# A change to a kernel

A Trainium2 kernel in raw Bass. Each change is traced through the code before it is run; then its result is given, and at the end why.

## The inputs

From the reference program:

~~~python
kernel_name = 'mk_adj_preln_d2_adj_r2_8e2663'
~~~

The reference program's inputs, by name, type and shape:

~~~text
x: float32 [128, 128, 128]
adj: float32 [128, 128]
L0_gnn_W1: float32 [128, 128]
L0_gnn_b1: float32 [128]
L0_gnn_W2: float32 [128, 128]
L0_gnn_b2: float32 [128]
L1_gnn_Wg0: float32 [128, 128]
L1_gnn_bg0: float32 [128]
L1_gnn_Wg1: float32 [128, 128]
L1_gnn_bg1: float32 [128]
L1_gnn_Wih: float32 [4, 512, 128]
L1_gnn_Whh: float32 [4, 512, 128]
L1_gnn_bih: float32 [4, 512]
L1_gnn_bhh: float32 [4, 512]
~~~

## The kernel

This version passes the check below. Parts that the changes do not touch are left out, as marked.

~~~python
from contextlib import ExitStack
import concourse.bass as bass
from concourse import mybir
F32 = mybir.dt.float32
ALU = mybir.AluOpType
ACT = mybir.ActivationFunctionType
AX_X = mybir.AxisListType.X
N = 128
NB = 128
CB = 4
CW = CB * N
GROUP = 4
GROUPS = NB // (CB * GROUP)
SKIPS = 4
GATES = 4
EPS = 1e-5
LOAD_PARTS = 8
# ... lines 18 to 30 stand in the diff
LSTM_BATCHES = {1: 4, 2: 8, 3: 8, 4: 16}
def gates_of(step):
    return [I_, G_, F_, O_] if step > 0 else [I_, G_, O_]
def lstm_plan():
    plan, units, gates, prods = {}, 0, 0, 0
# ... lines 36 to 50 left out
def build_program(nc, x, adj, W1, b1, W2, b2, Wg0, bg0, Wg1, bg1, Wih, Whh, bih, bhh, out):
    with ExitStack() as ctx:
        def sb(name, shape):
            return ctx.enter_context(nc.sbuf_tensor(name, shape, F32))
        def sem(name):
            return ctx.enter_context(nc.semaphore(name))
        X = sb("X", [N, NB * N])
        H = sb("H", [N, NB * N])
        gate_weights = sb("gate_weights", [N, 2 * SKIPS * GATES * N])
        ident = sb("ident", [N, N + 2])
        ones = sb("ones", [N, N])
        below = sb("below", [N, N])
        adj_s = sb("adj_s", [N, N])
        adj_T = sb("adj_T", [N, N])
        U = sb("U", [N, N])
        U_T = sb("U_T", [N, N])
        w1, w2 = sb("w1", [N, N]), sb("w2", [N, N])
        wg0, wg1 = sb("wg0", [N, N]), sb("wg1", [N, N])
        bias_rows = sb("bias_rows", [20, N])
        bias_rows2 = sb("bias_rows2", [16, N])
        bias_cols = sb("bias_cols", [N, 20])
# ... lines 72 to 87 stand in the diff
            taken[0] += width
            assert taken[0] <= 12 * CW
            return work[:, taken[0] - width:taken[0]]
        lap, AX, B, Q_T, scratch = tile(), tile(N + 1), tile(), tile(), tile()
        A, x_col = AX[:, 0:N], AX[:, N:N + 1]
        next_row, Z, x_diag, e_next = tile(), tile(), tile(), tile(1)
        d_row, e_row, neg_e2 = tile(), tile(), tile()
        pivots = tile(N * SHIFTS)
        recips, shifts, counts = tile(2 * SHIFTS), tile(SHIFTS), tile(SHIFTS)
        d_less_lam, q_fwd, q_bwd, r_fwd, r_bwd = tile(), tile(), tile(), tile(), tile()
        Y, Y_T, LU, E = tile(), tile(), tile(), tile()
        pivots_v = pivots.rearrange("p (k s) -> p k s", s=SHIFTS)
        def slot(i):
            return work[:, i * CW:(i + 1) * CW]
        ln_slot = [slot(j) for j in range(GROUP)]
        slot_a = [slot(GROUP + j) for j in range(GROUP)]
        slot_b = [slot(2 * GROUP + j) for j in range(GROUP)]
# ... lines 105 to 110 left out
        N_BLOCKS = 2 * SKIPS * GATES
        bank = [ctx.enter_context(nc.psum_tensor(f"bank{i}", [N, 512], F32)) for i in range(8)]
        p_x, p_row, p_prod, p_q = (bank[i][:, 0:N] for i in range(4))
        p_norm2 = bank[2][:, N:N + 1]
        small_loaded, weights_loaded, x_loaded = sem("small_loaded"), sem("weights_loaded"), sem("x_loaded")
        stored, consts = sem("stored"), sem("consts")
        degree_psum, degree_ready, degree_root = sem("degree_psum"), sem("degree_ready"), sem("degree_root")
        inv_root_ready, inv_root_row = sem("inv_root_ready"), sem("inv_root_row")
        half_lap_ready, half_lap_T = sem("half_lap_ready"), sem("half_lap_T")
        setup_pe, setup_dve = sem("setup_pe"), sem("setup_dve")
        blocks_turned, blocks_copied = sem("blocks_turned"), sem("blocks_copied")
        dve_step = sem("dve_step")
        a_ready, x_col_ready, x_diag_ready, x_row_ready = sem("a_ready"), sem("x_col_ready"), sem("x_diag_ready"), sem("x_row_ready")
# ... lines 124 to 132 stand in the diff
        lam_ready, lam_row, e_ready, correction_psum = sem("lam_ready"), sem("lam_row"), sem("e_ready"), sem("correction_psum")
# ... lines 134 to 147 stand in the diff
            return Hv[:, bass.ds(b0, LSTM_BATCHES[p]), step:step + p * (N // p - 1) + 1:p]
        def unit(t, p):
            nb, nw = LSTM_BATCHES[p], N // p
            return t[:, 0:nb * nw].rearrange("p (b w) -> p b w", w=nw)
        block = ctx.enter_context(nc.Block())
        @block.sync
        def _(sp):
# ... lines 155 to 163 left out
            part = NB // LOAD_PARTS
# ... lines 165 to 172 left out
        WEIGHT_LOADS = 16 * 12
        @block.gpsimd
        def _(gp):
            pool = nc.gpsimd
            pool.memset(ones[:, :], 1.0).then_inc(consts, 1)
            pool.memset(tiny_col, 1e-30).then_inc(consts, 1)
            pool.memset(eps_col, EPS).then_inc(consts, 1)
            pool.memset(ident[:, :], 0.0).then_inc(consts, 1)
# ... lines 181 to 189 stand in the diff
                               base=0, pattern=[[-1, N]], channel_multiplier=1).then_inc(consts, 1)
            gp.wait_ge(ln1_done, NB)
            gp.wait_ge(vectors_ready, 1)
            for j in range(GROUP):
                pool.tensor_copy(ln_slot[j], H[:, j * CW:(j + 1) * CW]).then_inc(ln_slot_ready, 1)
            with gp.Fori(1, GROUPS) as g:
# ... lines 196 to 201 left out
            with gp.Fori(1, NB // CB // 2) as c:
                for j in range(2):
                    gp.wait_ge(h_turned, c * 2 + (j - 1))
                    pool.tensor_copy(ln_slot[j], H[:, bass.ds(c * (2 * CW) + j * CW, CW)]).then_inc(h_copied, 1)
        @block.scalar
        def _(act):
# ... lines 208 to 264 stand in the diff
                    def gates(a, s):
                        u, g, _ = unit_offsets(a, s)
                        act.wait_ge(h_ready, it * L['units'] + (L['units0'] + u - 1 + H_AHEAD))
                        for n, gi in enumerate(gates_of(s)):
                            act.wait_ge(gate_psum, it * L['gates'] + (L['gates0'] + g + n + 1))
                            c = (p - 1) * GATES + GATE_BLOCK[gi]
                            A_.activation(unit(gate_slot[a][gi], p), unit(bank[4 * a + gi], p), GATE_FUNC[gi],
                                          bias=bias_cols[:, c:c + 1]).then_inc(gate_ready, 1)
# ... lines 273 to 285 left out
                                tanh_c(a, s)
        @block.tensor
        def _(pe):
            T = nc.tensor
# ... lines 290 to 301 stand in the diff
            pe.wait_ge(setup_dve, 2)
            mm(bank[6][:, 0:N], b2_col.to_broadcast([N, N]), ident[:, 0:N]).then_inc(setup_pe, 1)
            mm(bank[7][:, 0:N], bg1_col.to_broadcast([N, N]), ident[:, 0:N]).then_inc(setup_pe, 1)
            pe.wait_ge(setup_dve, 3)
            mm(bank[4][:, 0:N], ones[:, :], adj_T[:, :]).then_inc(setup_pe, 1)
            pe.wait_ge(setup_dve, 6)
            for m in range(N_BLOCKS):
                if m >= 16:
# ... lines 310 to 329 stand in the diff
            mm(p_row, Q_T, Y).then_inc(qy_psum, 1)
            mm(p_prod, Y, Q_T).then_inc(qy_psum, 1)
            with pe.Fori(0, REFINEMENTS) as r:
                pe.wait_ge(u_ready, r + 1)
                pe.wait_ge(ut_ready, r + 1)
                mm(p_row, lap, U[:, :]).then_inc(lu_psum, 1)
                mm(p_x, U[:, :], U[:, :]).then_inc(gram_psum, 1)
                pe.wait_ge(lu_ready, r + 1)
                mm(p_prod, U[:, :], LU).then_inc(rayleigh_psum, 1)
                pe.wait_ge(lam_ready, r + 1)
                mm(p_q, small[:, 3:4].to_broadcast([N, N]), ident[:, 0:N]).then_inc(lam_row, 1)
                pe.wait_ge(e_ready, r + 1)
                mm(p_x, U_T[:, :], E).then_inc(correction_psum, 1)
# ... lines 343 to 356 stand in the diff
                for j in range(GROUP):
                    pe.wait_ge(agg_ready, nth(j))
                    mm(bank[4 + j][:, :], w1[:, :], slot_a[j]).then_inc(hidden_psum, 1)
                for j in range(GROUP):
                    pe.wait_ge(hidden_ready, nth(j))
                    per_batch(bank[j], slot_b[j], w2[:, :]).then_inc(mlp_psum, 1)
# ... lines 363 to 373 stand in the diff
                    per_batch(bank[j], slot_b[j], wg1[:, :]).then_inc(g1_psum, 1)
# ... lines 375 to 381 stand in the diff
                with pe.Fori(0, L['iters']) as it:
                    for s in range(p):
                        for a in range(2):
                            u, g, _ = unit_offsets(a, s)
# ... lines 386 to 390 left out
                            for gi in gates_of(s):
# ... lines 392 to 394 left out
                                dst = unit(bank[4 * a + gi], p)
                                last = mm(dst, w_in, windows(p, it * (2 * nb) + a * nb, s), stop=(s == 0))
# ... lines 397 to 413 left out
        def _(dve):
            V = nc.vector
            done = [0]
            def then(ins):
                done[0] += 1
                ins.then_inc(dve_step, 1)
                dve.wait_ge(dve_step, done[0])
            def c(i):
                return small[:, i:i + 1]
            def stt(dst, in0, scalar, in1, op0, op1):
                return V.scalar_tensor_tensor(dst, in0, scalar, in1, op0, op1)
# ... lines 425 to 431 stand in the diff
            then(V.tensor_tensor(c(2), c(0), c(1), ALU.subtract))
            then(V.tensor_tensor(c(0), c(2), bank[0][:, 0:1], ALU.add))
            then(V.tensor_scalar(c(1), c(0), 0.0, None, ALU.is_gt))
            then(stt(c(2), c(1), -1.0, c(0), ALU.mult, ALU.add))
# ... lines 436 to 442 left out
            then(stt(scratch, ident[:, 0:N], c(0), adj_s[:, :], ALU.mult, ALU.subtract))
            dve.wait_ge(inv_root_row, 1)
            then(V.tensor_tensor(Z, scratch, p_row, ALU.mult))
            dve.wait_ge(inv_root_ready, 1)
            V.tensor_scalar(B, Z, c(6), 0.5, ALU.mult, ALU.mult).then_inc(half_lap_ready, 1)
# ... lines 448 to 474 stand in the diff
                    step[0] += 1
# ... lines 476 to 516 stand in the diff
                assert step[0] == OPS
            with dve.Fori(0, PLAIN_STEPS) as k:
                reflect(k, False)
            dve.wait_ge(x_loaded, 16 * LOAD_PARTS)
            with dve.Fori(PLAIN_STEPS, STEPS) as k:
                reflect(k, True)
            done[0] = before + STEPS * OPS
# ... lines 524 to 543 stand in the diff
            then(V.tensor_reduce(c(22), scratch, AX_X, ALU.max))
            then(V.tensor_reduce(c(23), d_row, AX_X, ALU.min))
            then(V.tensor_reduce(c(24), d_row, AX_X, ALU.max))
            low, cell, width, below_count, tmp = c(25), c(26), c(27), c(28), c(29)
# ... lines 548 to 562 stand in the diff
                V.tensor_tensor(pivots_v[:, HALF:N, :], d_row[:, HALF:N].unsqueeze(2).to_broadcast([N, HALF, SHIFTS]),
                                all_shifts, ALU.subtract).then_inc(bwd_pivot, 1)
# ... lines 565 to 572 stand in the diff
                        ALU.mult, ALU.add).then_inc(fwd_pivot, 1)
                    dve.wait_ge(bwd_recip, ps * (HALF - 1) + k)
                    stt(pivots_v[:, q, :], recips[:, SHIFTS:2 * SHIFTS], neg_e2[:, q:q + 1], pivots_v[:, q, :],
# ... lines 576 to 593 stand in the diff
            V.tensor_copy(q_fwd[:, 0:1], d_less_lam[:, 0:1]).then_inc(fwd_pivot, 1)
            V.tensor_copy(q_bwd[:, N - 1:N], d_less_lam[:, N - 1:N]).then_inc(bwd_pivot, 1)
            pivots0, recips0 = PASSES * HALF, PASSES * (HALF - 1)
# ... lines 597 to 604 stand in the diff
                    ALU.mult, ALU.add).then_inc(fwd_pivot, 1)
                dve.wait_ge(bwd_recip, recips0 + k)
                stt(q_bwd[:, q:q + 1], r_bwd[:, q + 1:q + 2], neg_e2[:, q:q + 1], d_less_lam[:, q:q + 1],
                    ALU.mult, ALU.add).then_inc(bwd_pivot, 1)
            dve.wait_ge(fwd_pivot, pivots0 + N)
# ... lines 610 to 666 left out
            with dve.Fori(0, REFINEMENTS) as r:
# ... lines 668 to 697 left out
                V.tensor_tensor(U[:, :], U[:, :], p_x, ALU.add).then_inc(u_ready, 1)
                V.tensor_tensor(U_T[:, :], U_T[:, :], p_row, ALU.add).then_inc(ut_ready, 1)
                assert step[0] == REFINE_OPS
            done[0] = refine0 + REFINEMENTS * REFINE_OPS
            dve.wait_ge(ut_ready, REFINEMENTS + 1)
# ... lines 703 to 769 stand in the diff
                with dve.Fori(0, L['iters']) as it:
                    def cell_state(a, s_):
                        u, g, pr = unit_offsets(a, s_)
                        gates0 = L['gates0'] + GATES_AHEAD + g
# ... lines 774 to 824 left out
~~~

## The check

Each version is built for the chip and then run in the instruction-level simulator with its race detector on. The run must end, and the outputs must be finite and agree with the reference within bounds. A version can fail by a data race, a semaphore race, a deadlock, NaN or inf, wrong values, a read of memory that it has not written, or a refusal by the build. The simulator fills memory that was never written with NaN and refuses most reads of bytes that still belong to an earlier tile.

## Change 1, to the kernel above

~~~diff
--- before.py
+++ after.py
@@ -18,13 +18,15 @@
 STEPS = N - 2
 LN_PER_STEP = 2
 PLAIN_STEPS = STEPS - NB // LN_PER_STEP
-SHIFTS = 16
-PASSES = 5
+SHIFTS = 24
+LOCAL_PASSES = 2
+PASSES = 1 + LOCAL_PASSES
 HALF = N // 2
 REFINEMENTS = 3
 CLOSE = 2e-6
 DEFLATED = 3.4e-7
 BIG = 1e18
+TINY = 1e-30
 GATE_BLOCK = (0, 2, 1, 3)
 GATE_FUNC = (ACT.Sigmoid, ACT.Tanh, ACT.Sigmoid, ACT.Sigmoid)
 I_, G_, F_, O_ = range(4)
@@ -72,16 +74,15 @@
         b1_col, b2_col, bg0_col, bg1_col = (bias_cols[:, i:i + 1] for i in range(16, 20))
         b2_row, bg1_row = sb("b2_row", [N, N]), sb("bg1_row", [N, N])
         bg0_term = sb("bg0_term", [N, N])
-        ln1_stats = sb("ln1_stats", [N, 6 * NB])
-        ln1_mean, ln1_tmp = sb("ln1_mean", [N, NB]), sb("ln1_tmp", [N, NB])
-        ln1_scale, ln1_shift = sb("ln1_scale", [N, NB]), sb("ln1_shift", [N, NB])
-        ln2_stats = sb("ln2_stats", [N, GROUP * 6 * CB])
-        ln2 = sb("ln2", [N, GROUP * 6 * CB])
+        ln_stats = sb("ln_stats", [N, 6 * NB])
+        ln_mean2, ln_var = sb("ln_mean2", [N, NB]), sb("ln_var", [N, NB])
+        ln_scale, ln_shift = sb("ln_scale", [N, NB]), sb("ln_shift", [N, NB])
         small = sb("small", [N, 32])
         sign_tmp = sb("sign_tmp", [N, 64])
         const_cols = sb("const_cols", [N, 4])
         tiny_col, eps_col, row_index = (const_cols[:, i:i + 1] for i in range(3))
         shift_index = sb("shift_index", [N, SHIFTS])
+        col_index = sb("col_index", [N, N])
         work = sb("work", [N, 12 * CW])
         taken = [0]
         def tile(width=N):
@@ -124,9 +125,11 @@
         e_next_ready, next_row_psum, next_row_ready = sem("e_next_ready"), sem("next_row_psum"), sem("next_row_ready")
         prod_ready, norm_ready, v_ready, tv_ready = sem("prod_ready"), sem("norm_ready"), sem("v_ready"), sem("tv_ready")
         bv_ready, vq_ready, q_ready = sem("bv_ready"), sem("vq_ready"), sem("q_ready")
-        ln1_var_ready, ln1_std_ready, ln1_scales, ln1_done = sem("ln1_var_ready"), sem("ln1_std_ready"), sem("ln1_scales"), sem("ln1_done")
+        ln_var_ready, ln_std_ready, ln_scales, ln1_done = sem("ln_var_ready"), sem("ln_std_ready"), sem("ln_scales"), sem("ln1_done")
+        alpha_ready, index_sum_ready, index_ready = sem("alpha_ready"), sem("index_sum_ready"), sem("index_ready")
         tri_ready, tri_rows = sem("tri_ready"), sem("tri_rows")
         fwd_pivot, bwd_pivot, fwd_recip, bwd_recip = sem("fwd_pivot"), sem("bwd_pivot"), sem("fwd_recip"), sem("bwd_recip")
+        fwd_nonzero, bwd_nonzero = sem("fwd_nonzero"), sem("bwd_nonzero")
         y_norm2, y_norm, y_ready, y_turned, y_copied = sem("y_norm2"), sem("y_norm"), sem("y_ready"), sem("y_turned"), sem("y_copied")
         qy_psum, u_ready, ut_ready = sem("qy_psum"), sem("u_ready"), sem("ut_ready")
         lu_psum, lu_ready, gram_psum, rayleigh_psum = sem("lu_psum"), sem("lu_ready"), sem("gram_psum"), sem("rayleigh_psum")
@@ -134,14 +137,14 @@
         signed_ready, signed_turned, vectors_ready = sem("signed_ready"), sem("signed_turned"), sem("vectors_ready")
         ln_slot_ready, agg_psum, agg_ready = sem("ln_slot_ready"), sem("agg_psum"), sem("agg_ready")
         hidden_psum, hidden_ready, mlp_psum, mlp_ready = sem("hidden_psum"), sem("hidden_ready"), sem("mlp_psum"), sem("mlp_ready")
-        back_psum, x1_ready, var_ready, std_ready = sem("back_psum"), sem("x1_ready"), sem("var_ready"), sem("std_ready")
-        scales_ready, ln2_ready = sem("scales_ready"), sem("ln2_ready")
+        back_psum, x1_ready, ln2_ready = sem("back_psum"), sem("x1_ready"), sem("ln2_ready")
+        stats_ready = sem("stats_ready")
         z_psum, z_ready, g0_psum, g0_biased, g0_ready = sem("z_psum"), sem("z_ready"), sem("g0_psum"), sem("g0_biased"), sem("g0_ready")
         g1_psum, g1_ready, mix_psum, state_ready = sem("g1_psum"), sem("g1_ready"), sem("mix_psum"), sem("state_ready")
         gate_psum, gate_ready, c_ready, tanh_ready = sem("gate_psum"), sem("gate_ready"), sem("c_ready"), sem("tanh_ready")
         h_ready, cell_prod = sem("h_ready"), sem("cell_prod")
         h_copied, h_turned, result_ready = sem("h_copied"), sem("h_turned"), sem("result_ready")
-        GATES_AHEAD, H_AHEAD = 8, 2
+        GATES_AHEAD, H_AHEAD, STATES_AHEAD = 8, 2, GROUP
         def rows4(a):
             return a.rearrange("p (b d) -> p b d", d=N)
         def windows(p, b0, step):
@@ -181,9 +184,11 @@
             pool.memset(below[:, :], 1.0).then_inc(consts, 1)
             pool.iota(shift_index[:, :], [[1, SHIFTS]], base=1, channel_multiplier=0,
                       allow_small_or_imprecise_dtypes=True).then_inc(consts, 1)
+            pool.iota(col_index[:, :], [[1, N]], base=0, channel_multiplier=0,
+                      allow_small_or_imprecise_dtypes=True).then_inc(consts, 1)
             pool.iota(row_index, [[0, 1]], base=0, channel_multiplier=1,
                       allow_small_or_imprecise_dtypes=True).then_inc(consts, 1)
-            gp.wait_ge(consts, 7)
+            gp.wait_ge(consts, 8)
             pool.affine_select(out=ident[:, 0:N], in_=ident[:, 0:N], compare_op=ALU.not_equal, fill=1.0,
                                base=0, pattern=[[-1, N]], channel_multiplier=1).then_inc(consts, 1)
             pool.affine_select(out=below[:, :], in_=below[:, :], compare_op=ALU.is_gt, fill=0.0,
@@ -208,57 +213,62 @@
             A_ = nc.scalar
             act.wait_ge(degree_ready, 1)
             A_.activation(small[:, 4:5], small[:, 3:4], ACT.Sqrt).then_inc(degree_root, 1)
-            act.wait_ge(consts, 9)
+            act.wait_ge(consts, 10)
             A_.copy(e_next, ident[:, 1:2]).then_inc(e_next_ready, 1)
             with act.Fori(0, STEPS) as k:
-                act.wait_ge(next_row_psum, k + 1)
-                A_.copy(next_row, p_row).then_inc(next_row_ready, 1)
                 act.wait_ge(prod_ready, k + 1)
                 A_.activation(small[:, 10:11], p_norm2, ACT.Sqrt, bias=tiny_col).then_inc(norm_ready, 1)
+                act.wait_ge(alpha_ready, k + 1)
+                A_.copy(next_row, p_row).then_inc(next_row_ready, 1)
                 A_.copy(e_next, ident[:, bass.ds(k + 2, 1)]).then_inc(e_next_ready, 1)
-            act.wait_ge(ln1_var_ready, 1)
-            A_.activation(ln1_tmp[:, :], ln1_tmp[:, :], ACT.Sqrt, bias=eps_col, scale=1.0 / N).then_inc(ln1_std_ready, 1)
-            act.wait_ge(ln1_scales, 2)
-            act.wait_ge(blocks_turned, N_BLOCKS)
+            def ln_std():
+                A_.activation(ln_var[:, :], ln_var[:, :], ACT.Sqrt, bias=eps_col, scale=1.0 / N).then_inc(ln_std_ready, 1)
+            act.wait_ge(ln_var_ready, 1)
+            ln_std()
+            for m in range(N_BLOCKS // 4):
+                act.wait_ge(blocks_turned, 4 * (m + 1))
+                A_.copy(gate_weights[:, m * 512:(m + 1) * 512], bank[4 + m % 4][:, :]).then_inc(blocks_copied, 1)
+            act.wait_ge(ln_scales, 2)
             with act.Fori(0, NB) as b:
                 A_.activation(H[:, bass.ds(b * N, N)], X[:, bass.ds(b * N, N)], ACT.Relu,
-                              bias=ln1_shift[:, bass.ds(b, 1)], scale=ln1_scale[:, bass.ds(b, 1)]).then_inc(ln1_done, 1)
+                              bias=ln_shift[:, bass.ds(b, 1)], scale=ln_scale[:, bass.ds(b, 1)]).then_inc(ln1_done, 1)
             act.wait_ge(y_norm2, 1)
             A_.activation(small[:, 31:32], small[:, 30:31], ACT.Sqrt).then_inc(y_norm, 1)
             A_.copy(sign_tmp[:, 63:64], small[:, 30:31]).then_inc(gate_ready, GATES_AHEAD)
+            A_.copy(sign_tmp[:, 62:63], small[:, 30:31]).then_inc(state_ready, STATES_AHEAD)
             act.wait_ge(vectors_ready, 1)
             with act.Fori(0, GROUPS) as g:
-                def nth(j):
-                    return g * GROUP + (j + 1)
-                for j in range(GROUP):
-                    act.wait_ge(agg_psum, nth(j))
+                for j in range(GROUP):
+                    act.wait_ge(agg_psum, g * GROUP + (j + 1))
                     A_.copy(slot_a[j], bank[j][:, :]).then_inc(agg_ready, 1)
                 for j in range(GROUP):
-                    act.wait_ge(hidden_psum, nth(j))
+                    act.wait_ge(hidden_psum, g * GROUP + (j + 1))
                     A_.activation(slot_b[j], bank[4 + j][:, :], ACT.Relu, bias=b1_col).then_inc(hidden_ready, 1)
-                def normalise(j):
-                    act.wait_ge(scales_ready, g * (2 * GROUP) + 2 * (j + 1))
-                    o = 6 * CB * j
-                    for b in range(CB):
-                        last = A_.activation(slot_b[j][:, b * N:(b + 1) * N],
-                                             X[:, bass.ds(g * (GROUP * CW) + (j * CW + b * N), N)], ACT.Relu,
-                                             bias=ln2[:, o + 5 * CB + b:o + 5 * CB + b + 1],
-                                             scale=ln2[:, o + 4 * CB + b:o + 4 * CB + b + 1])
-                    last.then_inc(ln2_ready, 1)
-                for j in range(GROUP):
-                    o = 6 * CB * j
-                    act.wait_ge(var_ready, nth(j))
-                    A_.activation(ln2[:, o + 3 * CB:o + 4 * CB], ln2[:, o + 2 * CB:o + 3 * CB], ACT.Sqrt,
-                                  bias=eps_col, scale=1.0 / N).then_inc(std_ready, 1)
-                    if j:
-                        normalise(j - 1)
-                normalise(GROUP - 1)
-                for j in range(GROUP):
-                    act.wait_ge(g0_biased, nth(j))
+            act.wait_ge(ln_var_ready, 2)
+            ln_std()
+            act.wait_ge(ln_scales, 4)
+            def normalise(g, j):
+                for b in range(CB):
+                    at = g * (GROUP * CB) + (j * CB + b)
+                    last = A_.activation(ln_slot[j][:, b * N:(b + 1) * N], X[:, bass.ds(at * N, N)], ACT.Relu,
+                                         bias=ln_shift[:, bass.ds(at, 1)], scale=ln_scale[:, bass.ds(at, 1)])
+                last.then_inc(ln2_ready, 1)
+            def second_layer(g, more):
+                for j in range(GROUP):
+                    act.wait_ge(g0_biased, g * GROUP + (j + 1))
                     A_.activation(slot_b[j], slot_b[j], ACT.Relu).then_inc(g0_ready, 1)
-                for j in range(GROUP):
-                    act.wait_ge(mix_psum, nth(j))
+                if more:
+                    for j in range(GROUP):
+                        act.wait_ge(z_psum, g * GROUP + (j + 1))
+                        normalise(g + 1, j)
+                for j in range(GROUP):
+                    act.wait_ge(mix_psum, g * GROUP + (j + 1))
                     A_.activation(H[:, bass.ds(g * (GROUP * CW) + j * CW, CW)], bank[4 + j][:, :], ACT.Relu).then_inc(state_ready, 1)
+            for j in range(GROUP):
+                normalise(0, j)
+            with act.Fori(0, GROUPS - 1) as g:
+                second_layer(g, True)
+            second_layer(GROUPS - 1, False)
             for p in range(1, SKIPS + 1):
                 L = PLAN[p]
                 with act.Fori(0, L['iters']) as it:
@@ -290,12 +300,26 @@
             def mm(dst, lhsT, rhs, **kw):
                 return T.matmul(dst, lhsT, rhs, start=kw.get("start", True), stop=kw.get("stop", True))
             pe.wait_ge(small_loaded, 16)
-            pe.wait_ge(consts, 9)
+            pe.wait_ge(consts, 10)
             mm(bank[0][:, 0:1], adj_s[:, :], ones[:, 0:1]).then_inc(degree_psum, 1)
             pe.wait_ge(inv_root_ready, 1)
             mm(p_row, small[:, 6:7].to_broadcast([N, N]), ident[:, 0:N]).then_inc(inv_root_row, 1)
             pe.wait_ge(half_lap_ready, 1)
             T.transpose(p_x, B, ident[:, 0:N]).then_inc(half_lap_T, 1)
+            with pe.Fori(0, STEPS) as k:
+                pe.wait_ge(e_next_ready, k + 1)
+                pe.wait_ge(a_ready, k + 1)
+                mm(p_row, e_next.to_broadcast([N, N]), A).then_inc(next_row_psum, 1)
+                pe.wait_ge(x_col_ready, k + 1)
+                mm(bank[2][:, 0:N + 1], x_col.to_broadcast([N, N]), AX).then_inc(prod_ready, 1)
+                pe.wait_ge(x_diag_ready, k + 1)
+                mm(p_x, ones[:, :], x_diag).then_inc(x_row_ready, 1)
+                pe.wait_ge(v_ready, k + 1)
+                pe.wait_ge(q_ready, k + 1)
+                mm(p_q, small[:, 14:15].to_broadcast([N, N]), Q_T).then_inc(vq_ready, 1)
+            pe.wait_ge(tri_ready, 2)
+            mm(p_x, ones[:, :], x_diag).then_inc(tri_rows, 1)
+            mm(p_row, ones[:, :], Z).then_inc(tri_rows, 1)
             pe.wait_ge(setup_dve, 1)
             T.transpose(bank[4][:, 0:20], bias_rows[:, :], ident[0:20, 0:20]).then_inc(setup_pe, 1)
             T.transpose(bank[5][:, 0:N], adj_s[:, :], ident[:, 0:N]).then_inc(setup_pe, 1)
@@ -310,20 +334,8 @@
                     pe.wait_ge(blocks_copied, m // 4 - 3)
                 T.transpose(bank[4 + m // 4 % 4][:, (m % 4) * N:(m % 4 + 1) * N], staged_weights[:, m, :],
                             ident[:, 0:N]).then_inc(blocks_turned, 1)
-            with pe.Fori(0, STEPS) as k:
-                pe.wait_ge(e_next_ready, k + 1)
-                pe.wait_ge(a_ready, k + 1)
-                mm(p_row, e_next.to_broadcast([N, N]), A).then_inc(next_row_psum, 1)
-                pe.wait_ge(x_col_ready, k + 1)
-                mm(bank[2][:, 0:N + 1], x_col.to_broadcast([N, N]), AX).then_inc(prod_ready, 1)
-                pe.wait_ge(x_diag_ready, k + 1)
-                mm(p_x, ones[:, :], x_diag).then_inc(x_row_ready, 1)
-                pe.wait_ge(v_ready, k + 1)
-                pe.wait_ge(q_ready, k + 1)
-                mm(p_q, small[:, 14:15].to_broadcast([N, N]), Q_T).then_inc(vq_ready, 1)
-            pe.wait_ge(tri_ready, 2)
-            mm(p_x, ones[:, :], x_diag).then_inc(tri_rows, 1)
-            mm(p_row, ones[:, :], Z).then_inc(tri_rows, 1)
+            pe.wait_ge(index_sum_ready, 1)
+            mm(bank[2][:, 0:1], B, ones[:, 0:1]).then_inc(index_ready, 1)
             pe.wait_ge(y_ready, 1)
             T.transpose(p_x, Y_T, ident[:, 0:N]).then_inc(y_turned, 1)
             pe.wait_ge(y_copied, 1)
@@ -343,14 +355,14 @@
                 mm(p_row, E, U_T[:, :]).then_inc(correction_psum, 1)
             pe.wait_ge(signed_ready, 1)
             T.transpose(p_x, U_T[:, :], ident[:, 0:N]).then_inc(signed_turned, 1)
+            def per_batch(dst, src, rhs):
+                for b in range(CB):
+                    last = mm(dst[:, b * N:(b + 1) * N], src[:, b * N:(b + 1) * N], rhs)
+                return last
             pe.wait_ge(vectors_ready, 1)
             with pe.Fori(0, GROUPS) as g:
                 def nth(j):
                     return g * GROUP + (j + 1)
-                def per_batch(dst, src, rhs):
-                    for b in range(CB):
-                        last = mm(dst[:, b * N:(b + 1) * N], src[:, b * N:(b + 1) * N], rhs)
-                    return last
                 for j in range(GROUP):
                     pe.wait_ge(ln_slot_ready, nth(j))
                     per_batch(bank[j], ln_slot[j], U[:, :]).then_inc(agg_psum, 1)
@@ -363,11 +375,15 @@
                 for j in range(GROUP):
                     pe.wait_ge(mlp_ready, nth(j))
                     mm(bank[4 + j][:, :], U_T[:, :], slot_a[j]).then_inc(back_psum, 1)
+            with pe.Fori(0, GROUPS) as g:
+                def nth(j):
+                    return g * GROUP + (j + 1)
                 for j in range(GROUP):
                     pe.wait_ge(ln2_ready, nth(j))
-                    per_batch(bank[j], slot_b[j], adj_T[:, :]).then_inc(z_psum, 1)
+                    per_batch(bank[j], ln_slot[j], adj_T[:, :]).then_inc(z_psum, 1)
                 for j in range(GROUP):
                     pe.wait_ge(z_ready, nth(j))
+                    pe.wait_ge(state_ready, g * GROUP + (j + 1 - GROUP + STATES_AHEAD))
                     mm(bank[4 + j][:, :], wg0[:, :], slot_a[j]).then_inc(g0_psum, 1)
                 for j in range(GROUP):
                     pe.wait_ge(g0_ready, nth(j))
@@ -375,7 +391,7 @@
                 for j in range(GROUP):
                     pe.wait_ge(g1_ready, nth(j))
                     per_batch(bank[4 + j], slot_a[j], adj_T[:, :]).then_inc(mix_psum, 1)
-            pe.wait_ge(state_ready, GROUPS * GROUP)
+            pe.wait_ge(state_ready, GROUPS * GROUP + STATES_AHEAD)
             for p in range(1, SKIPS + 1):
                 L, nb = PLAN[p], LSTM_BATCHES[p]
                 pe.wait_ge(h_ready, L['units0'] + H_AHEAD)
@@ -425,7 +441,7 @@
             def diagonal(dst, src):
                 return V.tensor_tensor_reduce(scratch, src, ident[:, 0:N], 1.0, 0.0, ALU.mult, ALU.add, dst)
             dve.wait_ge(small_loaded, 16)
-            dve.wait_ge(consts, 9)
+            dve.wait_ge(consts, 10)
             dve.wait_ge(degree_psum, 1)
             then(V.tensor_reduce(c(0), adj_s[:, :], AX_X, ALU.add))
             then(diagonal(c(1), adj_s[:, :]))
@@ -448,27 +464,14 @@
             dve.wait_ge(half_lap_T, 1)
             dve.wait_ge(half_lap_ready, 1)
             then(V.tensor_tensor(lap, B, p_x, ALU.add))
-            dve.wait_ge(weights_loaded, WEIGHT_LOADS)
-            V.tensor_tensor(bias_rows[0:16, :], bias_rows[0:16, :], bias_rows2[:, :], ALU.add).then_inc(setup_dve, 1)
-            dve.wait_ge(setup_pe, 1)
-            V.tensor_copy(bias_cols[:, :], bank[4][:, 0:20]).then_inc(setup_dve, 1)
-            dve.wait_ge(setup_pe, 2)
-            V.tensor_copy(adj_T[:, :], bank[5][:, 0:N]).then_inc(setup_dve, 1)
-            dve.wait_ge(setup_pe, 4)
-            V.tensor_copy(b2_row[:, :], bank[6][:, 0:N]).then_inc(setup_dve, 1)
-            V.tensor_copy(bg1_row[:, :], bank[7][:, 0:N]).then_inc(setup_dve, 1)
-            dve.wait_ge(setup_pe, 5)
-            dve.wait_ge(setup_dve, 2)
-            V.tensor_scalar(bg0_term[:, :], bank[4][:, 0:N], bg0_col, None, ALU.mult).then_inc(setup_dve, 1)
-            for m in range(N_BLOCKS // 4):
-                dve.wait_ge(blocks_turned, 4 * (m + 1))
-                V.tensor_copy(gate_weights[:, m * 512:(m + 1) * 512], bank[4 + m % 4][:, :]).then_inc(blocks_copied, 1)
-            V.memset(c(32 - 1), 0.0).then_inc(h_ready, H_AHEAD)
+            V.memset(c(31), 0.0).then_inc(h_ready, H_AHEAD)
             V.tensor_copy(A, lap).then_inc(a_ready, 1)
+            V.tensor_tensor(x_col, lap[:, 0:1], below[:, 0:1], ALU.mult).then_inc(x_col_ready, 1)
             V.tensor_copy(Q_T, ident[:, 0:N]).then_inc(q_ready, 1)
-            before, OPS = done[0], 11
-            sgn, absa, sigma, nonzero, v_col = c(11), c(12), c(10), c(13), c(14)
-            alpha, beta, den, rden, ntau, tv_col, bv = c(15), c(16), c(17), c(18), c(19), c(20), c(21)
+            before, OPS = done[0], 12
+            sgn, neg_abs, sigma, nonzero, v_col = c(11), c(12), c(10), c(13), c(14)
+            alpha, beta, nden, rden, ntau, tv_col, bv = c(15), c(16), c(17), c(18), c(19), c(20), c(21)
+            next_v, next_b = c(8), c(9)
             def reflect(k, with_stats):
                 step = [0]
                 def ops(ins):
@@ -476,41 +479,44 @@
                     ins.then_inc(dve_step, 1)
                 def after(n):
                     dve.wait_ge(dve_step, k * OPS + (before + n))
-                dve.wait_ge(a_ready, k + 1)
-                V.tensor_tensor(x_col, A[:, bass.ds(k, 1)], below[:, bass.ds(k, 1)], ALU.mult).then_inc(x_col_ready, 1)
                 dve.wait_ge(x_col_ready, k + 1)
                 V.tensor_scalar(x_diag, ident[:, 0:N], x_col, None, ALU.mult).then_inc(x_diag_ready, 1)
                 if with_stats:
                     for i in range(LN_PER_STEP):
                         b = k * LN_PER_STEP + (i - PLAIN_STEPS * LN_PER_STEP)
-                        V.bn_stats(ln1_stats[:, bass.ds(b * 6, 6)], X[:, bass.ds(b * N, N)])
-                dve.wait_ge(next_row_ready, k + 1)
-                ops(V.tensor_copy(alpha, next_row[:, bass.ds(k, 1)]))
-                after(1)
+                        V.bn_stats(ln_stats[:, bass.ds(b * 6, 6)], X[:, bass.ds(b * N, N)])
+                dve.wait_ge(next_row_psum, k + 1)
+                V.tensor_copy(alpha, p_row[:, bass.ds(k, 1)]).then_inc(alpha_ready, 1)
+                dve.wait_ge(alpha_ready, k + 1)
+                ops(stt(neg_abs, alpha, -1.0, alpha, ALU.mult, ALU.min))
                 ops(V.tensor_scalar(sgn, alpha, 0.0, 2.0, ALU.is_ge, ALU.mult))
-                ops(stt(absa, alpha, -1.0, alpha, ALU.mult, ALU.max))
+                after(2)
+                dve.wait_ge(norm_ready, k + 1)
+                ops(stt(nden, neg_abs, sigma, sigma, ALU.subtract, ALU.mult))
+                ops(stt(beta, sgn, -1.0, sigma, ALU.add, ALU.mult))
+                ops(stt(nonzero, neg_abs, neg_abs, p_norm2, ALU.mult, ALU.is_lt))
                 after(3)
-                dve.wait_ge(norm_ready, k + 1)
-                ops(stt(beta, sgn, -1.0, sigma, ALU.add, ALU.mult))
-                ops(stt(den, sigma, absa, sigma, ALU.add, ALU.mult))
-                ops(stt(nonzero, absa, absa, p_norm2, ALU.mult, ALU.is_lt))
+                ops(V.reciprocal(rden, nden))
                 after(4)
                 stt(v_col, ident[:, bass.ds(k + 1, 1)], beta, x_col, ALU.mult, ALU.add).then_inc(v_ready, 1)
+                dve.wait_ge(next_row_ready, k + 1)
+                ops(stt(Z, next_row, beta, p_prod, ALU.mult, ALU.add))
+                after(6)
+                dve.wait_ge(v_ready, k + 1)
+                stt(tv_col, v_col, rden, nonzero, ALU.mult, ALU.mult).then_inc(tv_ready, 1)
+                ops(V.tensor_tensor(ntau, rden, nonzero, ALU.mult))
                 dve.wait_ge(x_row_ready, k + 1)
                 ops(V.tensor_tensor(p_x[:, bass.ds(k + 1, 1)], alpha, beta, ALU.add))
-                after(5)
-                ops(V.reciprocal(rden, den))
-                ops(stt(Z, next_row, beta, p_prod, ALU.mult, ALU.add))
-                after(8)
-                ops(stt(ntau, rden, -1.0, nonzero, ALU.mult, ALU.mult))
-                after(10)
-                dve.wait_ge(v_ready, k + 1)
-                V.tensor_tensor(tv_col, v_col, ntau, ALU.mult).then_inc(tv_ready, 1)
+                after(7)
                 dve.wait_ge(tv_ready, k + 1)
                 ops(stt(B, Z, tv_col, A, ALU.mult, ALU.add))
-                after(11)
+                ops(stt(next_v, alpha, beta, below[:, bass.ds(k + 1, 1)], ALU.add, ALU.mult))
+                after(10)
                 V.tensor_tensor_reduce(scratch, B, p_x, ntau, 0.0, ALU.mult, ALU.add, bv).then_inc(bv_ready, 1)
+                ops(V.tensor_tensor(next_b, B[:, bass.ds(k + 1, 1)], below[:, bass.ds(k + 1, 1)], ALU.mult))
+                after(12)
                 dve.wait_ge(bv_ready, k + 1)
+                stt(x_col, next_v, bv, next_b, ALU.mult, ALU.add).then_inc(x_col_ready, 1)
                 stt(A, p_x, bv, B, ALU.mult, ALU.add).then_inc(a_ready, 1)
                 dve.wait_ge(vq_ready, k + 1)
                 stt(Q_T, p_q, tv_col, Q_T, ALU.mult, ALU.add).then_inc(q_ready, 1)
@@ -524,20 +530,36 @@
             dve.wait_ge(a_ready, STEPS + 1)
             V.tensor_tensor(x_diag, ident[:, 0:N], A, ALU.mult).then_inc(tri_ready, 1)
             V.tensor_tensor(Z, ident[:, 1:N + 1], A, ALU.mult).then_inc(tri_ready, 1)
-            def half(i):
-                return ln1_stats[:, i:6 * (NB - 1) + i + 1:6]
-            then(V.tensor_tensor(ln1_tmp[:, :], half(1), half(4), ALU.subtract))
-            then(stt(ln1_tmp[:, :], ln1_tmp[:, :], N / 4.0, ln1_tmp[:, :], ALU.mult, ALU.mult))
-            then(V.tensor_tensor(ln1_tmp[:, :], ln1_tmp[:, :], half(2), ALU.add))
-            then(V.tensor_tensor(ln1_mean[:, :], half(1), half(4), ALU.add))
-            V.tensor_tensor(ln1_tmp[:, :], ln1_tmp[:, :], half(5), ALU.add).then_inc(ln1_var_ready, 1)
+            def ln_variance():
+                def half(i):
+                    return ln_stats[:, i:6 * (NB - 1) + i + 1:6]
+                then(V.tensor_tensor(ln_var[:, :], half(1), half(4), ALU.subtract))
+                then(stt(ln_var[:, :], ln_var[:, :], N / 4.0, ln_var[:, :], ALU.mult, ALU.mult))
+                then(V.tensor_tensor(ln_var[:, :], ln_var[:, :], half(2), ALU.add))
+                then(V.tensor_tensor(ln_mean2[:, :], half(1), half(4), ALU.add))
+                V.tensor_tensor(ln_var[:, :], ln_var[:, :], half(5), ALU.add).then_inc(ln_var_ready, 1)
+            def ln_factors(n):
+                dve.wait_ge(ln_std_ready, n)
+                V.reciprocal(ln_scale[:, :], ln_var[:, :]).then_inc(ln_scales, 1)
+                dve.wait_ge(ln_scales, 2 * n - 1)
+                stt(ln_shift[:, :], ln_mean2[:, :], -0.5, ln_scale[:, :], ALU.mult, ALU.mult).then_inc(ln_scales, 1)
+            ln_variance()
             dve.wait_ge(tri_rows, 2)
             then(V.tensor_copy(d_row, p_x))
             then(V.tensor_copy(e_row, p_row))
-            dve.wait_ge(ln1_std_ready, 1)
-            V.reciprocal(ln1_scale[:, :], ln1_tmp[:, :]).then_inc(ln1_scales, 1)
-            dve.wait_ge(ln1_scales, 1)
-            stt(ln1_shift[:, :], ln1_mean[:, :], -0.5, ln1_scale[:, :], ALU.mult, ALU.mult).then_inc(ln1_scales, 1)
+            ln_factors(1)
+            dve.wait_ge(weights_loaded, WEIGHT_LOADS)
+            V.tensor_tensor(bias_rows[0:16, :], bias_rows[0:16, :], bias_rows2[:, :], ALU.add).then_inc(setup_dve, 1)
+            dve.wait_ge(setup_pe, 1)
+            V.tensor_copy(bias_cols[:, :], bank[4][:, 0:20]).then_inc(setup_dve, 1)
+            dve.wait_ge(setup_pe, 2)
+            V.tensor_copy(adj_T[:, :], bank[5][:, 0:N]).then_inc(setup_dve, 1)
+            dve.wait_ge(setup_pe, 4)
+            V.tensor_copy(b2_row[:, :], bank[6][:, 0:N]).then_inc(setup_dve, 1)
+            V.tensor_copy(bg1_row[:, :], bank[7][:, 0:N]).then_inc(setup_dve, 1)
+            dve.wait_ge(setup_pe, 5)
+            dve.wait_ge(setup_dve, 2)
+            V.tensor_scalar(bg0_term[:, :], bank[4][:, 0:N], bg0_col, None, ALU.mult).then_inc(setup_dve, 1)
             then(stt(scratch, e_row, -1.0, e_row, ALU.mult, ALU.mult))
             then(V.tensor_scalar(neg_e2, scratch, 1e-30, None, ALU.subtract))
             then(stt(scratch, e_row, -1.0, e_row, ALU.mult, ALU.max))
@@ -548,15 +570,9 @@
             then(stt(low, c(22), -2.0001, c(23), ALU.mult, ALU.add))
             then(stt(tmp, c(22), 2.0001, c(24), ALU.mult, ALU.add))
             then(V.tensor_tensor(width, tmp, low, ALU.subtract))
-            pass0, PASS_OPS = done[0], 11
-            with dve.Fori(0, PASSES) as ps:
-                step = [0]
-                def then_pass(ins):
-                    step[0] += 1
-                    ins.then_inc(dve_step, 1)
-                    dve.wait_ge(dve_step, ps * PASS_OPS + (pass0 + step[0]))
-                then_pass(V.tensor_scalar(cell, width, 1.0 / (SHIFTS + 1), None, ALU.mult))
-                then_pass(V.tensor_scalar(shifts, shift_index[:, :], cell, low, ALU.mult, ALU.add))
+            def nonzero_pivot(pivot):
+                return V.tensor_scalar(pivot, pivot, TINY, None, ALU.add)
+            def count_negative(ps, go):
                 all_shifts = shifts.unsqueeze(1).to_broadcast([N, HALF, SHIFTS])
                 V.tensor_tensor(pivots_v[:, 0:HALF, :], d_row[:, 0:HALF].unsqueeze(2).to_broadcast([N, HALF, SHIFTS]),
                                 all_shifts, ALU.subtract).then_inc(fwd_pivot, 1)
@@ -565,8 +581,12 @@
                 for k in range(1, HALF):
                     q = N - 1 - k
                     dve.wait_ge(fwd_pivot, ps * HALF + k)
+                    nonzero_pivot(pivots_v[:, k - 1, :]).then_inc(fwd_nonzero, 1)
+                    dve.wait_ge(bwd_pivot, ps * HALF + k)
+                    nonzero_pivot(pivots_v[:, q + 1, :]).then_inc(bwd_nonzero, 1)
+                    dve.wait_ge(fwd_nonzero, ps * (HALF - 1) + k)
                     V.reciprocal(recips[:, 0:SHIFTS], pivots_v[:, k - 1, :]).then_inc(fwd_recip, 1)
-                    dve.wait_ge(bwd_pivot, ps * HALF + k)
+                    dve.wait_ge(bwd_nonzero, ps * (HALF - 1) + k)
                     V.reciprocal(recips[:, SHIFTS:2 * SHIFTS], pivots_v[:, q + 1, :]).then_inc(bwd_recip, 1)
                     dve.wait_ge(fwd_recip, ps * (HALF - 1) + k)
                     stt(pivots_v[:, k, :], recips[:, 0:SHIFTS], neg_e2[:, k - 1:k], pivots_v[:, k, :],
@@ -576,18 +596,42 @@
                         ALU.mult, ALU.add).then_inc(bwd_pivot, 1)
                 dve.wait_ge(fwd_pivot, ps * HALF + HALF)
                 dve.wait_ge(bwd_pivot, ps * HALF + HALF)
-                then_pass(V.reciprocal(recips[:, 0:SHIFTS], pivots_v[:, HALF - 1, :]))
-                then_pass(stt(pivots_v[:, HALF, :], recips[:, 0:SHIFTS], neg_e2[:, HALF - 1:HALF], pivots_v[:, HALF, :],
-                              ALU.mult, ALU.add))
-                then_pass(V.tensor_scalar(pivots, pivots, 0.0, None, ALU.is_lt))
-                then_pass(V.tensor_reduce(counts, pivots.rearrange("p (k s) -> p s k", s=SHIFTS), AX_X, ALU.add))
+                go(nonzero_pivot(pivots_v[:, HALF - 1, :]))
+                go(V.reciprocal(recips[:, 0:SHIFTS], pivots_v[:, HALF - 1, :]))
+                go(stt(pivots_v[:, HALF, :], recips[:, 0:SHIFTS], neg_e2[:, HALF - 1:HALF], pivots_v[:, HALF, :],
+                       ALU.mult, ALU.add))
+                go(V.tensor_scalar(pivots, pivots, 0.0, None, ALU.is_lt))
+                go(V.tensor_reduce(counts, pivots.rearrange("p (k s) -> p s k", s=SHIFTS), AX_X, ALU.add))
+            then(V.tensor_scalar(cell, width, 1.0 / (N * SHIFTS), None, ALU.mult))
+            then(V.tensor_scalar(width, cell, float(SHIFTS), None, ALU.mult))
+            then(V.tensor_scalar(tmp, row_index, width, low, ALU.mult, ALU.add))
+            then(V.tensor_scalar(shifts, shift_index[:, :], cell, tmp, ALU.mult, ALU.add))
+            count_negative(0, then)
+            then(V.tensor_tensor(pivots.rearrange("p (s j) -> p s j", s=SHIFTS),
+                                 col_index[:, :].unsqueeze(1).to_broadcast([N, SHIFTS, N]),
+                                 counts.unsqueeze(2).to_broadcast([N, SHIFTS, N]), ALU.is_ge))
+            V.tensor_reduce(B, pivots.rearrange("p (s j) -> p j s", s=SHIFTS), AX_X, ALU.add).then_inc(index_sum_ready, 1)
+            dve.wait_ge(index_ready, 1)
+            then(stt(tmp, bank[2][:, 0:1], cell, low, ALU.mult, ALU.add))
+            then(V.tensor_copy(low, tmp))
+            then(V.tensor_copy(width, cell))
+            pass0, PASS_OPS = done[0], 12
+            with dve.Fori(1, PASSES) as ps:
+                step = [0]
+                def then_pass(ins):
+                    step[0] += 1
+                    ins.then_inc(dve_step, 1)
+                    dve.wait_ge(dve_step, ps * PASS_OPS + (pass0 - PASS_OPS + step[0]))
+                then_pass(V.tensor_scalar(cell, width, 1.0 / (SHIFTS + 1), None, ALU.mult))
+                then_pass(V.tensor_scalar(shifts, shift_index[:, :], cell, low, ALU.mult, ALU.add))
+                count_negative(ps, then_pass)
                 then_pass(V.tensor_scalar(shifts, counts, row_index, None, ALU.is_le))
                 then_pass(V.tensor_reduce(below_count, shifts, AX_X, ALU.add))
                 then_pass(stt(tmp, below_count, cell, low, ALU.mult, ALU.add))
                 then_pass(V.tensor_copy(low, tmp))
                 then_pass(V.tensor_copy(width, cell))
                 assert step[0] == PASS_OPS
-            done[0] = pass0 + PASSES * PASS_OPS
+            done[0] = pass0 + LOCAL_PASSES * PASS_OPS
             lam = c(28)
             then(stt(lam, width, 0.5, low, ALU.mult, ALU.add))
             then(V.tensor_scalar(d_less_lam, d_row, lam, None, ALU.subtract))
@@ -597,8 +641,12 @@
             for k in range(1, N):
                 q = N - 1 - k
                 dve.wait_ge(fwd_pivot, pivots0 + k)
+                nonzero_pivot(q_fwd[:, k - 1:k]).then_inc(fwd_nonzero, 1)
+                dve.wait_ge(bwd_pivot, pivots0 + k)
+                nonzero_pivot(q_bwd[:, q + 1:q + 2]).then_inc(bwd_nonzero, 1)
+                dve.wait_ge(fwd_nonzero, recips0 + k)
                 V.reciprocal(r_fwd[:, k - 1:k], q_fwd[:, k - 1:k]).then_inc(fwd_recip, 1)
-                dve.wait_ge(bwd_pivot, pivots0 + k)
+                dve.wait_ge(bwd_nonzero, recips0 + k)
                 V.reciprocal(r_bwd[:, q + 1:q + 2], q_bwd[:, q + 1:q + 2]).then_inc(bwd_recip, 1)
                 dve.wait_ge(fwd_recip, recips0 + k)
                 stt(q_fwd[:, k:k + 1], r_fwd[:, k - 1:k], neg_e2[:, k - 1:k], d_less_lam[:, k:k + 1],
@@ -703,67 +751,34 @@
             V.tensor_scalar(U_T[:, :], U_T[:, :], sign, None, ALU.mult).then_inc(signed_ready, 1)
             dve.wait_ge(signed_turned, 1)
             V.tensor_copy(U[:, :], p_x).then_inc(vectors_ready, 1)
-            layers0, GROUP_OPS = done[0], GROUP * 5
+            def per_row(t):
+                return t[:, :].unsqueeze(1).to_broadcast([N, CB, N])
             with dve.Fori(0, GROUPS) as g:
-                def nth(j):
-                    return g * GROUP + (j + 1)
-                def chunk(j):
-                    return X[:, bass.ds(g * (GROUP * CW) + j * CW, CW)]
-                def per_row(t):
-                    return t[:, :].unsqueeze(1).to_broadcast([N, CB, N])
-                def field(j, i):
-                    return ln2[:, 6 * CB * j + CB * i:6 * CB * j + CB * (i + 1)]
-                for j in range(GROUP):
-                    dve.wait_ge(mlp_psum, nth(j))
+                for j in range(GROUP):
+                    dve.wait_ge(mlp_psum, g * GROUP + (j + 1))
                     V.tensor_tensor(rows4(slot_a[j]), rows4(bank[j][:, :]), per_row(b2_row), ALU.add).then_inc(mlp_ready, 1)
-                def residual(j):
-                    dve.wait_ge(back_psum, nth(j))
-                    if j:
-                        dve.wait_ge(x1_ready, nth(j - 1))
-                    V.tensor_tensor(chunk(j), chunk(j), bank[4 + j][:, :], ALU.add).then_inc(x1_ready, 1)
-                def scales(j):
-                    dve.wait_ge(std_ready, nth(j))
-                    V.reciprocal(field(j, 4), field(j, 3)).then_inc(scales_ready, 1)
-                    dve.wait_ge(scales_ready, g * (2 * GROUP) + (2 * j + 1))
-                    stt(field(j, 5), field(j, 0), -0.5, field(j, 4), ALU.mult, ALU.mult).then_inc(scales_ready, 1)
-                def statistics(j):
-                    o = 6 * CB * j
+                for j in range(GROUP):
+                    chunk = X[:, bass.ds(g * (GROUP * CW) + j * CW, CW)]
+                    dve.wait_ge(back_psum, g * GROUP + (j + 1))
+                    V.tensor_tensor(chunk, chunk, bank[4 + j][:, :], ALU.add).then_inc(x1_ready, 1)
+                    dve.wait_ge(x1_ready, g * GROUP + (j + 1))
+                    dve.wait_ge(x_loaded, 16 * LOAD_PARTS)
                     for b in range(CB):
-                        last = V.bn_stats(ln2_stats[:, o + 6 * b:o + 6 * b + 6],
-                                          X[:, bass.ds(g * (GROUP * CW) + (j * CW + b * N), N)])
-                    last.then_inc(dve_step, 1)
-                    at = layers0 + 5 * j
-                    def part(i):
-                        return ln2_stats[:, o + i:o + 6 * (CB - 1) + i + 1:6]
-                    def wait_step(n):
-                        dve.wait_ge(dve_step, g * GROUP_OPS + (at + n))
-                    wait_step(1)
-                    V.tensor_tensor(field(j, 1), part(1), part(4), ALU.subtract).then_inc(dve_step, 1)
-                    V.tensor_tensor(field(j, 2), part(2), part(5), ALU.add).then_inc(dve_step, 1)
-                    V.tensor_tensor(field(j, 0), part(1), part(4), ALU.add).then_inc(dve_step, 1)
-                    wait_step(2)
-                    stt(field(j, 1), field(j, 1), N / 4.0, field(j, 1), ALU.mult, ALU.mult).then_inc(dve_step, 1)
-                    wait_step(5)
-                    V.tensor_tensor(field(j, 2), field(j, 2), field(j, 1), ALU.add).then_inc(var_ready, 1)
-                residual(0)
-                for j in range(GROUP):
-                    if j < GROUP - 1:
-                        residual(j + 1)
-                    else:
-                        dve.wait_ge(x1_ready, nth(j))
-                        scales(j - 1)
-                    statistics(j)
-                    if 0 < j < GROUP - 1:
-                        scales(j - 1)
-                scales(GROUP - 1)
-                for j in range(GROUP):
-                    dve.wait_ge(z_psum, nth(j))
+                        at = g * (GROUP * CB) + (j * CB + b)
+                        last = V.bn_stats(ln_stats[:, bass.ds(at * 6, 6)], X[:, bass.ds(at * N, N)])
+                last.then_inc(stats_ready, 1)
+            dve.wait_ge(stats_ready, GROUPS)
+            ln_variance()
+            ln_factors(2)
+            with dve.Fori(0, GROUPS) as g:
+                for j in range(GROUP):
+                    dve.wait_ge(z_psum, g * GROUP + (j + 1))
                     V.tensor_copy(slot_a[j], bank[j][:, :]).then_inc(z_ready, 1)
                 for j in range(GROUP):
-                    dve.wait_ge(g0_psum, nth(j))
+                    dve.wait_ge(g0_psum, g * GROUP + (j + 1))
                     V.tensor_tensor(rows4(slot_b[j]), rows4(bank[4 + j][:, :]), per_row(bg0_term), ALU.add).then_inc(g0_biased, 1)
                 for j in range(GROUP):
-                    dve.wait_ge(g1_psum, nth(j))
+                    dve.wait_ge(g1_psum, g * GROUP + (j + 1))
                     V.tensor_tensor(rows4(slot_a[j]), rows4(bank[j][:, :]), per_row(bg1_row), ALU.add).then_inc(g1_ready, 1)
             for p in range(1, SKIPS + 1):
                 L, nb = PLAN[p], LSTM_BATCHES[p]
~~~

### Trace

1. The hunks, in order.
- Constants: SHIFTS 16→24, PASSES 5→3 (one global, two local), TINY.
- Allocation: ln1_* and ln2* become ln_stats, ln_mean2, ln_var, ln_scale, ln_shift; col_index is new.
- Semaphores: alpha_ready, index_sum_ready, index_ready, fwd_nonzero, bwd_nonzero, stats_ready are new; var_ready, std_ready, scales_ready go; STATES_AHEAD = 4.
- Pool: one more iota, consts 7→8, final 9→10.
- ACT: reordered reflection body, gate_weights copies, and one graph phase split into two loops.
- PE: reflection moved ahead of setup and transposes; a matmul into bank 2; graph loop split after `back_psum`; a state_ready wait.
- DVE: reflection rewritten (OPS 12), setup moved later, bisection rewritten, nonzero_pivot added, graph loop split.

2. Space in `work`, limit 12*512 = 6144 columns. lap, AX, B, Q_T, scratch: 641. next_row, Z, x_diag, e_next: 385, giving 1026. Three rows: 1410. pivots 128*24 = 3072: 4482. recips, shifts, counts 48+24+24: 4578. Five tiles: 5218. Four tiles: 5730. It fits. Outside `work`, col_index (512 bytes) is smaller than the removed ln2 pair (768 bytes).

3. Consts. The memsets and iotas before the wait go from 7 to 8, and the two affine_selects make 10. All three printed waiters move from 9 to 10. col_index is written before that, so its DVE read is covered.

4. Reflection counts. ops: neg_abs 1, sgn 2, nden 3, beta 4, nonzero 5, rden 6, Z 7, ntau 8, p_x 9, B 10, next_v 11, next_b 12. OPS = 12. `after(3)` covers nden, `after(4)` beta, `after(6)` nonzero and rden, `after(7)` Z, `after(10)` B, ntau and p_x, `after(12)` next_v and next_b. Does the B step read A too early? It comes after `next_row_psum` k+1, which PE gave after `a_ready` k+1. PSUM: DVE reads p_row (bank 1), and ACT reads it only after alpha_ready; ACT reads p_norm2 (bank 2), and DVE reads bank 2 only after norm_ready. The new x_col overwrites a value whose PE readers were ordered by norm_ready and x_row_ready. At k = 125 `below[:, 126]` is in range.

5. Setup order. Does the move make a cycle? PE finishes tri_rows, then waits setup_dve 1. DVE reaches it after ln_factors(1), which needs ACT's ln_std; ACT runs that right after its loop. setup_pe 1, 2, 4, 5 and setup_dve 1, 2, 3, 6 interleave without a cycle. ACT's last block copy waits blocks_turned 32, so the removed wait before writing H is still implied. PE's blocks_copied is now supplied by ACT, which is past ln_std. No cycle.

6. Bisection. Each count pass adds 64 to fwd_pivot and 63 to fwd_nonzero and fwd_recip; ps = 0, 1, 2 match `ps * HALF + k` and `ps * (HALF - 1) + k`, and recips0 = 3*63 fits what follows. PASS_OPS: 2 + 5 + 5 = 12, and ps starts at 1 with `pass0 - PASS_OPS`. The index matmul reads B after index_sum_ready and writes bank 2 column 0; the earlier readers of bank 2 finished in the reflection. The sum over shifts of counts <= j is the cell number, so the new low is sound.

7. Phase one of the graph layers, banks j and 4+j. For g = 0, j = 3, PE issues `mm(bank[4 + j][:, :], U_T[:, :], slot_a[j]).then_inc(back_psum, 1)`, the write to bank 7. DVE then runs `wait_ge(back_psum, g * GROUP + (j + 1))`, i.e. 4, and reads bank 7 in `V.tensor_tensor(chunk, chunk, bank[4 + j][:, :], ALU.add).then_inc(x1_ready, 1)`. After that the PE loop body ends.

8. What holds PE in g = 1? It waits `ln_slot_ready`, nth = 5..8, and writes banks 0–3. Those banks were read by DVE's mlp add, and mlp_ready 1..4 were waited before back, so banks 0–3 close. Next it waits `agg_ready` 5..8 and writes `mm(bank[4 + j][:, :], w1[:, :], slot_a[j]).then_inc(hidden_psum, 1)`, into banks 4–7. agg_ready comes from ACT, whose copy waits only agg_psum and whose queue before it holds hidden activations of g = 0. None of these waits on x1_ready.

9. Does another path order the residual read before that write? In the removed form the same PE iteration went on to wait `ln2_ready`, which followed DVE's residual through statistics and scales; z, g0 and mix then came before the next hidden. That wait now sits in a second loop. The printed PE lines never wait x1_ready or stats_ready. DVE's next increment seen by PE is mlp_ready for g = 1, which itself needs hidden and mlp of g = 1, so it comes too late. The only other supplier is Pool, through ln_slot_ready; its waits in lines 196–201 are left out. Its ln_slot copies need only that agg has read the slot and that H holds LN1, and nothing printed makes Pool follow x1_ready.

10. Timing by hand. DVE does residual(0), four bn_stats, residual(1), four bn_stats, and so on, so residual(3) of g = 0 stands behind twelve bn_stats and its own x1_ready waits. PE meanwhile needs the aggregation and ACT copies of g = 1 before overwriting bank 7. Overlap is plausible, and in any case no order is stated. The Trainium skill's PSUM page says two engines on one bank and quadrant at once raise a collision, and that the hardware does not arbitrate. Middle trips repeat it; the last has no following hidden, so it is free of it.

11. Phase two, briefly. normalise(g+1, j) waits z_psum of g, so ln_slot has been read. g0 at (g, j) waits state_ready 4g+j+1; state(g-1, j) with the 4 ahead gives 4+4(g-1)+j+1, equal. bank[j] for z is freed by g1_ready. slot_a rewritten by z of g+1 follows mix of g, since PE matmuls complete in order. Those close. gate_weights by ACT precede state_ready, which PE waits before the LSTM.

12. Weighing: counts, space and the reflection close. The fault that remains is PE's hidden matmul of group g+1 into banks 4–7 with nothing printed ordering it after DVE's residual read of group g. It is a missing order, which the race detector is expected to report before wrong values could be compared. The remaining doubt is Pool's unseen wait. The forecast is a data race on PSUM banks 4–7.

Verdict before the run: it fails with a data race (chance of passing: 12 in 100).

### Result

The version failed with a data race.

~~~text
PsumBankConflict: PSUM bank conflict (core 0): PE WRITE(bank4) and the earlier DVE READ(bank4) both use PSUM bank 4, partitions 0-31, and nothing orders them: the earlier instruction is DVE instruction #4884 and engine PE is only synchronized with DVE instructions through #4883.
Prior Instruction I-5639 : DVE TensorTensor out=[dt.float32@X_set:R[DVE_tmp_5644][[16384, 128], [1, 512]]] in=[dt.float32@X_set:R[DVE_tmp_5644][[16384, 128], [1, 512]], dt.float32@bank4_set:[[512, 128], [1, 512]]] op=AluOpType.add  update:S[x1_ready]++1
Current Instruction I-1224 :  PE Matmult wait:S[agg_ready]>=R[PE_tmp_1195] out=[dt.float32@bank4_set:[[512, 128], [1, 512]]] in=[dt.float32@work_set+2048:[[6144, 128], [1, 512]], dt.float32@w1_set:[[128, 128], [1, 128]]] start_tensor_calc=True stop_tensor_calc=True tile_size=(128, 128) tile_position=(0, 0)  update:S[hidden_psum]++1
~~~

## Trying a fix

Steps 8 and 9 found this. The named Matmult is hidden on `bank4`, j = 0, released by `agg_ready`; the unordered read is DVE #4884, the `x1_ready` residual. PE must wait for `x1_ready`; at the body's end one count covers banks 4 to 7.

~~~diff
--- before.py
+++ after.py
@@ -376,4 +376,5 @@
                     pe.wait_ge(mlp_ready, nth(j))
                     mm(bank[4 + j][:, :], U_T[:, :], slot_a[j]).then_inc(back_psum, 1)
+                pe.wait_ge(x1_ready, nth(GROUP - 1))
             with pe.Fori(0, GROUPS) as g:
                 def nth(j):
~~~

The wait for 4g + 4 puts all four residual reads of group g before any matmul of group g + 1. DVE reaches that count from `back_psum` of group g alone, so no cycle forms, and its later increments need later PE work. The second loop, which the stop hid, closes by the printed waits on `z_psum`, `g1_ready` and `state_ready`. What remains is accuracy after the new bisection and the left-out LSTM lines. Chance of passing: 85 in 100.

The patched version passed the check.

The run confirms that the added wait removes the reported conflict, and the check found no other fault behind it; the patched version was not run on a chip. It cures the fault but adds more order than needed: the aggregation matmuls of group g + 1, into banks 0 to 3, now also wait for all four residuals of group g. The forecast's "from `back_psum` of group g alone" is false: DVE also waits for `mlp_psum`, its own `x1_ready`, and `x_loaded`, none of which closes a cycle. Its claim that DVE's later increments need later PE work is false too: after the last residual of group g, DVE increments `stats_ready` with no further PE work, which also does no harm. That no cycle forms rested as well on the left-out Pool lines 196 to 201, which supply `ln_slot_ready`; the passing run bears it out.

## Why change 1 failed

The rule that decides is that accesses by two engines to the same PSUM bank and 32-partition quadrant must be ordered. Here PE's write needs a wait that follows, directly or through another engine, DVE's last read of the bank. Before the change `ln2_ready` gave it: that count needed `scales_ready`, and so DVE's residual, in the same PE iteration. The Trainium skill's PSUM page adds that the hardware does not arbitrate such accesses when they meet on one bank and quadrant, and raises `PSUM_COLLISION`.

The trace in hindsight. Steps 7 to 9 decided it. The recount of `work` (5730 of 6144), consts (10), OPS and PASS_OPS (12 each) and the `state_ready` values agrees. Step 9 rested partly on the left-out Pool lines; the message settles that doubt, since PE is ordered with DVE only through the instruction before the read. Step 10's overlap in time was a guess that the report does not need. The patched version passed, so the faults that the first stop could have hidden, in the second loop and after it, did not show.

To carry over. When a loop over groups is split in two, list for each PSUM bank which wait in the removed half kept the next iteration's matmul behind the last reader, and check that the first half still has a wait that does this, directly or through another engine.
